# A change to a kernel

A Trainium2 kernel in raw Bass. Each change is traced through the code before it is run; then its result is given, and at the end why.

## The inputs

From the reference program:

~~~python
kernel_name = 'mk_sandwich_d1_jaxref_r4_cc52a4'
_drawn_inputs = setup_inputs
def setup_inputs(seed: int=0):
    np.random.seed(seed)
    _w = jnp.asarray
    def _L0_attn_setup():
        import jax, jax.numpy as jnp
        import numpy as np
        import math
        D_MODEL = 256
        NUM_HEADS = 16
        key = jax.random.key(seed)
        k1, k2, k3 = jax.random.split(key, 3)
        B, S = (2, 512)
        x = jax.random.normal(k1, (B, S, D_MODEL), dtype=jnp.float32)
        W_kqv = jax.random.normal(k2, (D_MODEL, 3 * D_MODEL), dtype=jnp.float32) * (1.0 / math.sqrt(D_MODEL))
        m = jax.random.normal(k3, (NUM_HEADS, 1, 1), dtype=jnp.float32)
        return {'x': x, 'W_kqv': W_kqv, 'm': m}
    _L0_attn_in = _L0_attn_setup()
    def _L0_ffn_setup():
        import jax, jax.numpy as jnp
        import numpy as np
        D_IN, D_HID = (256, 1024)
        def _ternary(key, shape):
            return jax.random.randint(key, shape, -1, 2).astype(jnp.float32)
        def _tlin(x, w, s):
            return jnp.einsum('bsi,oi->bso', x, w) * s
        key = jax.random.key(seed)
        ks = jax.random.split(key, 12)
        inv = lambda fan: 1.0 / np.sqrt(fan).astype(np.float32)
        return {'x': jax.random.normal(ks[0], (4, 512, D_IN), dtype=jnp.float32), 'w1_w': _ternary(ks[1], (D_HID, D_IN)), 'w1_s': jax.random.uniform(ks[2], (D_HID,), dtype=jnp.float32) * inv(D_IN), 'w2_w': _ternary(ks[3], (D_HID, D_IN)), 'w2_s': jax.random.uniform(ks[4], (D_HID,), dtype=jnp.float32) * inv(D_IN), 'h1_w': _ternary(ks[5], (D_HID, D_HID)), 'h1_s': jax.random.uniform(ks[6], (D_HID,), dtype=jnp.float32) * inv(D_HID), 'h2_w': _ternary(ks[7], (D_HID, D_HID)), 'h2_s': jax.random.uniform(ks[8], (D_HID,), dtype=jnp.float32) * inv(D_HID), 'w3_w': _ternary(ks[9], (D_IN, D_HID)), 'w3_s': jax.random.uniform(ks[10], (D_IN,), dtype=jnp.float32) * inv(D_HID)}
    _L0_ffn_in = _L0_ffn_setup()
    _d = {'L0_attn_x': _L0_attn_in['x'], 'L0_attn_W_kqv': _L0_attn_in['W_kqv'], 'L0_attn_m': _L0_attn_in['m'], 'L0_ffn_w1_w': _L0_ffn_in['w1_w'], 'L0_ffn_w1_s': _L0_ffn_in['w1_s'], 'L0_ffn_w2_w': _L0_ffn_in['w2_w'], 'L0_ffn_w2_s': _L0_ffn_in['w2_s'], 'L0_ffn_h1_w': _L0_ffn_in['h1_w'], 'L0_ffn_h1_s': _L0_ffn_in['h1_s'], 'L0_ffn_h2_w': _L0_ffn_in['h2_w'], 'L0_ffn_h2_s': _L0_ffn_in['h2_s'], 'L0_ffn_w3_w': _L0_ffn_in['w3_w'], 'L0_ffn_w3_s': _L0_ffn_in['w3_s']}
    _x0 = _d['L0_attn_x']
    _d['L0_attn_x'] = jax.random.normal(jax.random.fold_in(jax.random.key(seed), 1), (2, 2048, 256), dtype=_x0.dtype)
    del _x0
    return _d
def setup_inputs(seed=0):
    import zlib
    import numpy as np
    out = dict(_drawn_inputs(seed))
    spreads = {}
    factors = {}
    for name, (base, spread) in spreads.items():
        noise = np.random.default_rng([zlib.crc32(name.encode()), seed]).standard_normal(out[name].shape)
        drawn = base * np.exp(spread * noise) if base else spread * noise
        out[name] = jnp.asarray(drawn.astype(out[name].dtype))
    for name, factor in factors.items():
        out[name] = (out[name] * factor).astype(out[name].dtype)
    return out
~~~

## The kernel

This version passes the check below. Parts that the changes do not touch are left out, as marked.

~~~python
import concourse.bass as bass
from concourse import mybir
from contextlib import ExitStack
F32 = mybir.dt.float32
F32R = mybir.dt.float32r
BF16 = mybir.dt.bfloat16
ALU = mybir.AluOpType
ACT = mybir.ActivationFunctionType
AX = mybir.AxisListType
RMAX = bass.bass_isa.ReduceOp.max
B, S, D = 2, 2048, 256
H = 16
HD = D // H
HID = 1024
P = 128
TB = 512
NT = TB // P
BLOCKS = B * S // TB
QB = S // TB
ST = S // P
DC = D // P
HC = HID // P
GH = 4
HG = H // GH
GROUPS = B * HG
VW = 32
EPS = 1e-5
SCORE_SCALE = 1.0 / D ** 0.5
R_MIX = 3 * HD
R_CUT = R_MIX + 2 * QB
# ... lines 31 to 36 stand in the diff
        last = nc.vector.bn_stats(st[:, t, :], x_of(t))
    last.then_inc(done, 1)
    dve.wait_ge(done, base + 1)
    dve.sem_inc(done, 1)
    for t in range(NT):
        last = nc.vector.bn_aggr(mv[:, t, :], st[:, t, :])
    last.then_inc(done, 1)
def inverse_deviation(nc, pool, mv, tmp, rs, env, done, base):
    nc.gpsimd.tensor_tensor(tmp[:, :], mv[:, :, 1], env["eps"][:, :], ALU.add).then_inc(done, 1)
    pool.wait_ge(done, base + 1)
    nc.gpsimd.tensor_tensor(rs[:, :], tmp[:, :], env["neg_half"][:, :], ALU.pow).then_inc(done, 1)
def stage_projections(nc, env):
    consts, kst, qst, vs = env["consts"], env["kst"], env["qst"], env["vs"]
    x, w_kqv, m = env["x"], env["w_kqv"], env["m"]
    with ExitStack() as ctx:
        def sb(name, shape, dt=F32):
            return ctx.enter_context(nc.sbuf_tensor(f"qkv_{name}", shape, dt))
        def bank(name, shape=(P, TB)):
            return ctx.enter_context(nc.psum_tensor(f"qkv_{name}", list(shape), F32))
        def sem(name):
            return ctx.enter_context(nc.semaphore(f"qkv_{name}"))
        ident = consts[:, 0:P]
        sel = consts[:, 3 * P:3 * P + 8]
        w_raw = sb("w_raw", [P, DC, 3 * D])
        w_hi = sb("w_hi", [P, DC, 3 * D], F32R)
        w_lo = sb("w_lo", [P, DC, 3 * D], F32R)
        m_col = sb("m_col", [P, 1])
        m_hi = sb("m_hi", [P, 1], F32R)
        m_lo = sb("m_lo", [P, 1])
        m_a = sb("m_a", [P, QB])
        m_b = sb("m_b", [P, QB])
        m_wide = sb("m_wide", [P, QB, TB], F32R)
        xs = [sb(f"xs{u}", [P, NT, D]) for u in range(2)]
        xn = [sb(f"xn{u}", [P, NT, D]) for u in range(2)]
        st = [sb(f"st{u}", [P, NT, 6]) for u in range(2)]
        mv = [sb(f"mv{u}", [P, NT, 2]) for u in range(2)]
        tmp = [sb(f"tmp{u}", [P, NT]) for u in range(2)]
        rs = [sb(f"rs{u}", [P, NT]) for u in range(2)]
        xh = [sb(f"xh{u}", [P, DC, TB], F32R) for u in range(2)]
        xl = [sb(f"xl{u}", [P, DC, TB], F32R) for u in range(2)]
        kqh = [sb(f"kqh{u}", [P, 2 * DC, TB], F32R) for u in range(2)]
        kql = [sb(f"kql{u}", [P, 2 * DC, TB], F32R) for u in range(2)]
        vt = [sb(f"vt{u}", [P, NT, H, VW]) for u in range(2)]
# ... lines 80 to 86 stand in the diff
        m_done = sem("m_done")
        m_out = sem("m_out")
        stats = sem("stats")
        rstd = sem("rstd")
        xn_done = sem("xn_done")
        x_t = sem("x_t")
        xh_done = sem("xh_done")
        xl_done = sem("xl_done")
        kq_ps = sem("kq_ps")
        kqh_done = sem("kqh_done")
        kql_done = sem("kql_done")
        v_ps = sem("v_ps")
        v_done = sem("v_done")
        v_ones = sem("v_ones")
        stored = [sem(f"stored{u}") for u in range(2)]
        out_free = sem("out_free")
# ... lines 103 to 129 stand in the diff
                                                 part[u][:, chunk, :].bitcast(F32)).then_inc(stored[u], 16)
                        sp.wait_ge(v_done, 2 * g + 4)
# ... lines 132 to 140 stand in the diff
            nc.gpsimd.memset(env["neg_half"][:, :], -0.5).then_inc(half_done, 1)
            for u in range(2):
                pool.dma_start(xs[u][:, :, :], x_blocks[u]).then_inc(x_in[u], 16)
            pool.wait_ge(half_done, 1)
            def one(g, u, load):
                pool.wait_ge(stats, STATS * g + STATS)
                inverse_deviation(nc, pool, mv[u], tmp[u], rs[u], env, rstd, 2 * g)
                if load:
                    pool.wait_ge(xn_done, g + 1)
                    pool.dma_start(xs[u][:, :, :], x_blocks[g + 2]).then_inc(x_in[u], 16)
            with pool.Fori(0, BLOCKS // 2 - 1) as r:
                for u in range(2):
                    one(2 * r + u, u, True)
            for u in range(2):
                one(BLOCKS - 2 + u, u, False)
        @block.vector
        def _(dve):
            for u in range(2):
                last = nc.vector.memset(vt[u][:, :, :, :], 0.0)
            last.then_inc(v_ones, 1)
            dve.wait_ge(v_ones, 1)
            for u in range(2):
                last = nc.vector.memset(vt[u][:, :, :, HD:HD + 1], 1.0)
# ... lines 164 to 176 stand in the diff
            dve.wait_ge(m_done, 2)
            nc.vector.tensor_scalar(m_a[:, :], sel[:, 0:QB], m_hi[:, :].bitcast(F32), None, ALU.mult).then_inc(m_done, 1)
            dve.wait_ge(m_done, 3)
            nc.vector.scalar_tensor_tensor(m_b[:, :], sel[:, QB:2 * QB], m_lo[:, :], m_a[:, :], ALU.mult, ALU.add).then_inc(m_done, 1)
            dve.wait_ge(m_done, 4)
            nc.vector.tensor_copy(m_wide[:, :, :], m_b[:, :].unsqueeze(2).broadcast_to([P, QB, TB])).then_inc(m_done, 1)
            def find_stats(g, u):
                dve.wait_ge(x_in[u], 8 * (g - u) + 16)
                layernorm_stats(nc, dve, lambda t: xs[u][:, t, :], st[u], mv[u], stats, STATS * g)
            def normalise(g, u):
                dve.wait_ge(rstd, 2 * g + 2)
                for t in range(NT):
                    last = nc.vector.tensor_scalar(xn[u][:, t, :], xs[u][:, t, :], mv[u][:, t, 0:1], rs[u][:, t:t + 1],
                                                   ALU.subtract, ALU.mult)
                last.then_inc(xn_done, 1)
            def x_lo(g, u):
                for c in range(DC):
                    dve.wait_ge(xh_done, DC * g + c + 1)
                    nc.vector.tensor_tensor(xl[u][:, c, :], ps_x[c][:, :], xh[u][:, c, :].bitcast(F32), ALU.subtract).then_inc(xl_done, 1)
            def kq_lo(g, u, c):
                dve.wait_ge(kqh_done, 2 * DC * g + c + 1)
                nc.vector.scalar_tensor_tensor(kql[u][:, c, :], ps_kq[c][:, :], 1.0 if c < DC else SCORE_SCALE,
                                               kqh[u][:, c, :].bitcast(F32), ALU.mult, ALU.subtract).then_inc(kql_done, 1)
            def body(g, u, more):
                if more:
                    find_stats(g + 1, 1 - u)
                dve.wait_ge(out_free, g + 1)
                kq_lo(g, u, 0)
                if more:
                    normalise(g + 1, 1 - u)
                for c in range(1, 2 * DC):
                    kq_lo(g, u, c)
                if more:
                    x_lo(g + 1, 1 - u)
            find_stats(0, 0)
            normalise(0, 0)
            x_lo(0, 0)
            with dve.Fori(0, BLOCKS // 2 - 1) as r:
                for u in range(2):
                    body(2 * r + u, u, True)
            body(BLOCKS - 2, 0, True)
# ... lines 218 to 224 stand in the diff
            def x_hi(g, u):
                for c in range(DC):
                    act.wait_ge(x_t, DC * g + c + 1)
                    nc.scalar.activation(xh[u][:, c, :], ps_x[c][:, :], ACT.Copy).then_inc(xh_done, 1)
            def body(g, u, more):
                act.wait_ge(out_free, g + 1)
                for c in range(2 * DC):
                    act.wait_ge(kq_ps, 2 * DC * g + c + 1)
                    nc.scalar.activation(kqh[u][:, c, :], ps_kq[c][:, :], ACT.Copy,
                                         scale=1.0 if c < DC else SCORE_SCALE).then_inc(kqh_done, 1)
                if more:
                    x_hi(g + 1, 1 - u)
                for v in range(2):
                    act.wait_ge(v_ps, 2 * g + v + 1)
                    nc.scalar.activation(vt[u][:, 2 * v:2 * v + 2, :, 0:HD],
                                         ps_v[v][:, :, :].rearrange("p t (h d) -> p t h d", d=HD), ACT.Copy).then_inc(v_done, 1)
            x_hi(0, 0)
            with act.Fori(0, BLOCKS // 2 - 1) as r:
                for u in range(2):
                    body(2 * r + u, u, True)
            body(BLOCKS - 2, 0, True)
            body(BLOCKS - 1, 1, False)
        @block.tensor
        def _(pe):
            def turn(g, u):
# ... lines 250 to 263 left out
                                                    start=(n == 0), stop=(n == 3 * DC - 1))
                            n += 1
                    last.then_inc(kq_ps, 1)
                if more:
                    turn(g + 1, 1 - u)
                for v in range(2):
                    pe.wait_ge(v_done, 2 * g + v + 1)
                    for j in range(2):
                        n = 0
                        for k in range(DC):
                            for w, xx in ((w_hi, xh), (w_hi, xl), (w_lo, xh)):
                                last = nc.tensor.matmul(ps_v[v][:, j, :], xx[u][:, k, (2 * v + j) * P:(2 * v + j + 1) * P],
                                                        w[:, k, 2 * D:3 * D], start=(n == 0), stop=(n == 3 * DC - 1))
                                n += 1
                    last.then_inc(v_ps, 1)
            turn(0, 0)
            pe.wait_ge(w_lo_done, 1)
            with pe.Fori(0, BLOCKS // 2 - 1) as r:
                for u in range(2):
                    body(2 * r + u, u, True)
            body(BLOCKS - 2, 0, True)
            body(BLOCKS - 1, 1, False)
MAX_UNITS = [(t, p, c, e) for t in range(ST) for p in range(GH // 2) for c in range(t // NT + 1) for e in range(2)]
STEPS = [(i, j) for i in range(QB) for j in range(NT * (i + 1))]
PER_STEP = len(MAX_UNITS) // len(STEPS)
# ... lines 289 to 295 stand in the diff
def max_events(first, last):
    ends = [sum(GH * NT * (i + 1) for i in range(b + 1)) for b in range(QB)]
    out = []
    for at in range(first, last, PER_STEP):
        events = []
        for k in range(at, at + PER_STEP):
            events.append(("max", MAX_UNITS[k]))
            if k + 1 in ends:
                events.append(("finish", ends.index(k + 1)))
        if at in ends:
            events.append(("cut", ends.index(at)))
        out.append(events)
    return out
def prologue_schedule():
    return [(what, arg, 0) for events in max_events(0, LEAD) for what, arg in events]
def group_schedule(more):
    own, ahead = max_events(LEAD, len(MAX_UNITS)), max_events(0, LEAD)
    out = []
    for s, (i, j) in enumerate(STEPS):
        out.append(("scores", s, 0))
        if s < len(own):
            out += [(what, arg, 0) for what, arg in own[s]]
        else:
            if s == len(own):
                out.append(("cut", QB - 1, 0))
            if more:
                out += [(what, arg, 1) for what, arg in ahead[s - len(own)]]
        if s:
            if s - 1 == first_step(STEPS[s - 1][0]) and s > 1:
                out.append(("turn", STEPS[s - 1][0] - 1, 0))
            out.append(("values", s - 1, 0))
    return out + [("values", len(STEPS) - 1, 0), ("turn", QB - 1, 0)]
def ring_events(schedule):
    return [x for x in schedule if x[0] in ("max", "cut", "turn")]
UNITS_PROLOGUE = len(ring_events(prologue_schedule()))
UNITS_GROUP = len(ring_events(group_schedule(True)))
RING_START = RING + (-UNITS_PROLOGUE) % RING
assert UNITS_GROUP % RING == 0 and LEAD + len(STEPS) * PER_STEP == len(MAX_UNITS) + LEAD
# ... lines 334 to 340 stand in the diff
        def bank(name, shape=(P, TB)):
            return ctx.enter_context(nc.psum_tensor(f"att_{name}", list(shape), F32))
# ... lines 343 to 351 stand in the diff
        cut_hi = [sb(f"cut_hi{n}", [GH * NT, P], F32R) for n in range(2)]
        cut_lo = [sb(f"cut_lo{n}", [GH * NT, P], F32R) for n in range(2)]
        o_t = sb("o_t", [P, TB])
        inv = sb("inv", [P, NT * GH])
# ... lines 356 to 363 stand in the diff
        pv_done = sem("pv_done")
        o_copied = sem("o_copied")
        ring_ps = sem("ring_ps")
        ring_used = sem("ring_used")
        max_done = sem("max_done")
# ... lines 369 to 390 stand in the diff
                        continue
                    w = QB * (n + ahead) + i
                    sp.wait_ge(ring_used, q0 + k + 1)
                    if not (isinstance(w, int) and w == 0):
                        sp.wait_ge(cut_set, 16 * CUTS * w)
                    for h in range(GH):
                        p, base = h // 2, HALF * (h % 2)
                        for r, src in enumerate((cut_hi, cut_lo)):
                            row = base + R_CUT + r
                            sp.dma_start(qs[(u + ahead) % 2][p][row:row + 1, i * TB:(i + 1) * TB].bitcast(F32),
                                         src[i % 2][h * NT:(h + 1) * NT, :].bitcast(F32)).then_inc(cut_set, 16)
            cuts(prologue_schedule(), RING_START, 0, 0)
            with sp.Fori(0, GROUPS // 2 - 1) as r:
                for u in range(2):
                    cuts(group_schedule(True), q_of(2 * r + u), 2 * r + u, u)
            cuts(group_schedule(True), q_of(GROUPS - 2), GROUPS - 2, 0)
            cuts(group_schedule(False), q_of(GROUPS - 1), GROUPS - 1, 1)
        @block.scalar
        def _(act):
            act.sem_inc(exp_done, 2)
            act.sem_inc(o_copied, 1)
            def group(n, u, more):
# ... lines 413 to 419 stand in the diff
                        if p == 0:
                            act.wait_ge(pv_done, len(STEPS) * n + s + 1)
                        nc.scalar.activation(probs[s % P_SLOTS][:, 2 * p:2 * p + 2, skip:TB], ps_s[p][:, :, skip:TB],
                                             ACT.Exp).then_inc(exp_done, 1)
                    if s == first_step(i) and i > 0:
                        copy_out(n, i - 1)
                copy_out(n, QB - 1)
            def copy_out(n, i):
                last_step = first_step(i + 1) - 1
                act.wait_ge(pv_done, len(STEPS) * n + last_step + 1 + P_SLOTS)
                nc.scalar.activation(o_t[:, :], ps_o[:, :], ACT.Copy).then_inc(o_copied, 1)
            with act.Fori(0, GROUPS // 2 - 1) as r:
                for u in range(2):
                    group(2 * r + u, u, True)
            group(GROUPS - 2, 0, True)
            group(GROUPS - 1, 1, False)
        @block.vector
        def _(dve):
            dve.sem_inc(ring_used, RING_START)
            for n in range(2):
                nc.vector.memset(neg_max[n][:, GH:, :], 0.0)
            def run(schedule, q0, bank0, n, u):
                q = k = 0
                for what, arg, ahead in schedule:
# ... lines 444 to 446 left out
                    if what == "finish":
                        dve.wait_ge(ring_used, q)
                        nc.vector.tensor_reduce(neg_max[arg % 2][:, 0:GH, :], part_max[:, :, NT * arg:NT * (arg + 1), 0:arg + 1],
# ... lines 450 to 453 left out
                        t, p, c, e = arg
                        w = P * (t % NT + 1) if c == t // NT else TB
                        nc.vector.reduce_max(part_max[:, 2 * p + e, t, c:c + 1], ring[bank][:, 0:w], axis=AX.X).then_inc(ring_used, 1)
                    elif what == "cut":
                        nc.vector.tensor_copy(cut_hi[arg % 2][:, :], ring[bank][0:GH * NT, 0:P]).then_inc(cut_part, 1)
                        dve.wait_ge(cut_part, QB * (n + ahead) + arg + 1)
                        nc.vector.tensor_tensor(cut_lo[arg % 2][:, :], ring[bank][0:GH * NT, 0:P], cut_hi[arg % 2][:, :].bitcast(F32),
                                                ALU.subtract).then_inc(ring_used, 1)
                    else:
                        o = ring[bank][:, :].rearrange("p (g c) -> p g c", c=VW)
                        dve.wait_ge(ring_used, q)
                        nc.vector.reciprocal(inv[:, :], o[:, :, HD]).then_inc(inv_done, 1)
                        dve.wait_ge(inv_done, QB * n + arg + 1)
                        dst = att[:, bass.ds(n // HG * ST + NT * arg, NT), bass.ds(n % HG * (GH * HD), GH * HD)].rearrange("p t (h d) -> p t h d", d=HD)
                        nc.vector.tensor_tensor(dst, o[:, :, 0:HD].rearrange("p (t h) d -> p t h d", h=GH),
                                                inv[:, :].rearrange("p (t h) -> p t h", h=GH).unsqueeze(3).broadcast_to([P, NT, GH, HD]),
                                                ALU.mult).then_inc(ring_used, 1)
                    k += 1
            run(prologue_schedule(), RING_START, RING_START % RING, 0, 0)
            with dve.Fori(0, GROUPS // 2 - 1) as r:
                for u in range(2):
                    run(group_schedule(True), q_of(2 * r + u), 0, 2 * r + u, u)
            run(group_schedule(True), q_of(GROUPS - 2), 0, GROUPS - 2, 0)
            run(group_schedule(False), q_of(GROUPS - 1), 0, GROUPS - 1, 1)
# ... lines 478 to 484 stand in the diff
                    pe.wait_ge(cut_set, 16 * CUTS * (QB * n + i + 1))
                skip = max(0, (j - NT * i) * P)
                for p in range(2):
                    pe.wait_ge(exp_done, 2 * len(STEPS) * n + 2 * s + p + 1)
                    for e in range(2):
                        rows = slice(HALF * e, HALF * e + R_ALL)
                        last = nc.tensor.matmul(ps_s[p][:, e, skip:TB], ks[u][p][rows, j * P:(j + 1) * P],
                                                qs[u][p][rows, i * TB + skip:(i + 1) * TB], start=True, stop=j < NT * i)
                    if j >= NT * i:
                        for e in range(2):
                            last = nc.tensor.matmul(ps_s[p][:, e, skip:skip + P], env["ident_b"][:, :], env["mask_kq"][:, :],
                                                    start=False, stop=True)
                    last.then_inc(scores_ps, 1)
            def values(n, u, s):
                i, j = STEPS[s]
                skip = max(0, (j - NT * i) * P)
                pe.wait_ge(exp_done, 2 * len(STEPS) * n + 2 * s + 2 + 2)
                if j == 0:
                    pe.wait_ge(o_copied, QB * n + i + 1)
                for h in range(GH):
                    last = nc.tensor.matmul(ps_o[VW * h:VW * (h + 1), skip:TB], vg[u][:, j, VW * h:VW * (h + 1)],
                                            probs[s % P_SLOTS][:, h, skip:TB], start=(j == 0), stop=(j == NT * (i + 1) - 1))
                last.then_inc(pv_done, 1)
            def run(schedule, q0, bank0, n, u):
                k = 0
                for what, arg, ahead in schedule:
                    if what == "scores":
                        scores(n, u, arg)
                    elif what == "values":
                        values(n, u, arg)
                    elif what != "finish":
# ... lines 516 to 521 stand in the diff
                            pe.wait_ge(max_done, QB * (n + ahead) + arg + 1)
                            last = nc.tensor.transpose(ring[(bank0 + k) % RING][:, 0:P], neg_max[arg % 2][:, :, :].rearrange("p h t -> p (h t)"), ident)
                        else:
                            pe.wait_ge(o_copied, QB * n + arg + 2)
                            for t in range(NT):
                                last = nc.tensor.transpose(ring[(bank0 + k) % RING][:, t * P:(t + 1) * P], o_t[:, t * P:(t + 1) * P], ident)
                        last.then_inc(ring_ps, 1)
                        k += 1
            def max_unit(bank, arg, u):
                t, p, c, e = arg
                diagonal = c == t // NT
                w = P * (t % NT + 1) if diagonal else TB
                rows = slice(HALF * e, HALF * e + R_CUT)
                last = nc.tensor.matmul(bank[:, 0:w], qs[u][p][rows, t * P:(t + 1) * P],
                                        ks[u][p][rows, c * TB:c * TB + w], start=True, stop=not diagonal)
                if diagonal:
                    last = nc.tensor.matmul(bank[:, w - P:w], env["ident_b"][:, :], env["mask_qk"][:, :], start=False, stop=True)
                return last
# ... lines 540 to 545 stand in the diff
                for u in range(2):
                    run(group_schedule(True), q_of(2 * r + u), 0, 2 * r + u, u)
            run(group_schedule(True), q_of(GROUPS - 2), 0, GROUPS - 2, 0)
            run(group_schedule(False), q_of(GROUPS - 1), 0, GROUPS - 1, 1)
W_PIECE = HID
def weight_piece(src, hi, lo, o, n):
    chunks = src.shape[0] // P
    assert chunks * n == W_PIECE
    return src.rearrange("(c p) n -> p c n", p=P)[:, :, o:o + n], hi[:, :, o:o + n], lo[:, :, o:o + n], chunks
def staged(stage, n, chunks):
    return stage[n % 2][:, :].rearrange("p (c n) -> p c n", c=chunks)
def load_pieces(sp, pieces, stage, w_in, w_lo_done):
    for n, (src, _, _, chunks) in enumerate(pieces):
        if n >= 2:
            sp.wait_ge(w_lo_done, n - 1)
        sp.dma_start(staged(stage, n, chunks), src).then_inc(w_in[n % 2], 16)
def piece_hi(nc, act, pieces, stage, n, w_in, w_hi_done):
    _, hi, _, chunks = pieces[n]
    act.wait_ge(w_in[n % 2], 16 * (n // 2 + 1))
    nc.scalar.activation(hi, staged(stage, n, chunks), ACT.Copy).then_inc(w_hi_done, 1)
def piece_lo(nc, dve, pieces, stage, n, w_hi_done, w_lo_done):
    _, hi, lo, chunks = pieces[n]
    dve.wait_ge(w_hi_done, n + 1)
    nc.vector.tensor_tensor(lo, staged(stage, n, chunks), hi.bitcast(F32), ALU.subtract).then_inc(w_lo_done, 1)
def largest_low_part(nc, dve, lows, w_lo_done, pieces, low_max, done):
# ... lines 571 to 576 left out
def low_over_partitions(nc, pool, low_max, low_all, done, all_done):
    n = low_max.shape[1] - 1
# ... lines 579 to 599 left out
def stage_ffn_in(nc, env):
    x, att, x1, h2 = env["x"], env["att"], env["x1"], env["h2"]
    with ExitStack() as ctx:
        def sb(name, shape, dt=F32):
            return ctx.enter_context(nc.sbuf_tensor(f"fin_{name}", shape, dt))
        def bank(name, shape=(P, TB)):
            return ctx.enter_context(nc.psum_tensor(f"fin_{name}", list(shape), F32))
        def sem(name):
            return ctx.enter_context(nc.semaphore(f"fin_{name}"))
# ... lines 609 to 626 left out
        w_in = [sem(f"w_in{n}") for n in range(2)]
# ... lines 628 to 638 left out
        block = ctx.enter_context(nc.Block())
# ... lines 640 to 642 left out
        def _(sp):
            sp.dma_start(scales[:, :, :], env["scales"]).then_inc(s_in, 16)
            sp.dma_start(xs[:, :, :], x_blocks[0]).then_inc(x_in, 16)
            load_pieces(sp, pieces, stage, w_in, w_lo_done)
# ... lines 647 to 659 left out
            with sp.Fori(0, LAST - 1) as g:
# ... lines 661 to 667 left out
        def _(pool):
            def deviations(first, last):
                with pool.Fori(first, last) as k:
# ... lines 671 to 676 left out
        def _(act):
# ... lines 678 to 686 left out
            def body(g, last, first=False):
                for o in range(HC):
# ... lines 689 to 692 left out
                    if first:
                        piece_hi(nc, act, pieces, stage, LAYER1_PIECES + o, w_in, w_hi_done)
# ... lines 695 to 702 left out
            for n in range(LAYER1_PIECES):
                piece_hi(nc, act, pieces, stage, n, w_in, w_hi_done)
            x_parts(0)
            body(0, False, first=True)
            with act.Fori(1, LAST) as g:
# ... lines 708 to 710 left out
        def _(dve):
            dve.sem_inc(hf_done, 2)
            dve.sem_inc(hl_done, 2)
            def prepare(g, first=False):
                a = att[:, bass.ds(g * NT, NT), :]
# ... lines 716 to 758 left out
            with dve.Fori(1, LAST) as g:
# ... lines 760 to 764 left out
        def _(pe):
# ... lines 766 to 786 left out
            def blocks(exact):
                with pe.Fori(1, LAST) as g:
# ... lines 789 to 793 left out
def stage_ffn_out(nc, env):
    x1, h2, out = env["x1"], env["h2"], env["out"]
    with ExitStack() as ctx:
        def sb(name, shape, dt=F32):
            return ctx.enter_context(nc.sbuf_tensor(f"fout_{name}", shape, dt))
        def bank(name, shape=(P, TB)):
            return ctx.enter_context(nc.psum_tensor(f"fout_{name}", list(shape), F32))
        def sem(name):
            return ctx.enter_context(nc.semaphore(f"fout_{name}"))
# ... lines 803 to 817 left out
        w_in = [sem(f"v_in{n}") for n in range(2)]
# ... lines 819 to 826 left out
        block = ctx.enter_context(nc.Block())
# ... lines 828 to 830 left out
        def _(sp):
# ... lines 832 to 835 left out
            load_pieces(sp, pieces, stage, w_in, w_lo_done)
# ... lines 837 to 845 left out
            with sp.Fori(0, LAST) as g:
# ... lines 847 to 850 left out
        def _(pool):
            low_over_partitions(nc, pool, low_max, low_all, low_done, low_all_done)
            with pool.Fori(0, BLOCKS) as k:
# ... lines 854 to 856 left out
        def _(act):
# ... lines 858 to 866 left out
            def body(g, last, first=False):
                for o in range(HC):
                    if first:
                        piece_hi(nc, act, pieces, stage, o + 1, w_in, w_hi_done)
# ... lines 871 to 875 left out
                if first:
                    piece_hi(nc, act, pieces, stage, HC + 1, w_in, w_hi_done)
# ... lines 878 to 880 left out
            piece_hi(nc, act, pieces, stage, 0, w_in, w_hi_done)
            body(0, False, first=True)
            with act.Fori(1, LAST) as g:
# ... lines 884 to 886 left out
        def _(dve):
# ... lines 888 to 923 left out
            with dve.Fori(1, LAST) as g:
# ... lines 925 to 927 left out
        def _(pe):
            def body(g, exact):
                for o in range(HC):
                    pe.wait_ge(w_lo_done, o + 1)
                    pe.wait_ge(gelu_done, HC * g + o + 1)
                    dense_512(nc, ps_3[o % 4][:, :], h2h, h2l, ah, al, HC, o, exact,
                              ready=(lambda c: pe.wait_ge(al_done, HC // 2 * g + c // 2 + 1)) if o == 0 else None).then_inc(l3_ps, 1)
                pe.wait_ge(w_lo_done, len(pieces))
                pairs = passes(w3h, w3l, bh, bl, exact)
                for t in range(NT):
                    pe.wait_ge(y_done, NT * g + t + 1)
                    n = 0
                    for c in range(HC):
                        if t == 0:
                            pe.wait_ge(bl_done, HC * g + c + 3)
                        for w, a in pairs:
                            last = nc.tensor.matmul(ps_y[t][:, 0:D], a[:, c, t * P:(t + 1) * P], w[:, c, :],
                                                    start=(n == 0), stop=(n == len(pairs) * HC - 1))
                            n += 1
                    last.then_inc(y_ps, 1)
            def blocks(exact):
                with pe.Fori(1, BLOCKS) as g:
                    body(g, exact)
            body(0, False)
            by_weights(pe, low_all, low_all_done, blocks)
# ... lines 953 to 960 stand in the diff
    with (
        nc.sbuf_tensor("consts", [P, 3 * P + 8], F32) as consts,
        nc.sbuf_tensor("ident_b", [P, P], BF16) as ident_b,
        nc.sbuf_tensor("mask_kq", [P, P], BF16) as mask_kq,
        nc.sbuf_tensor("mask_qk", [P, P], BF16) as mask_qk,
        nc.sbuf_tensor("neg_half", [P, NT], F32) as neg_half,
        nc.sbuf_tensor("eps", [P, NT], F32) as eps,
    ):
# ... lines 969 to 976 stand in the diff
        stage_ffn_out(nc, env)
def kernel(**inputs):
    import numpy as np
    import concourse.bacc as bacc
    from concourse import mybir as _mybir
    from concourse.bass_utils import run_bass_kernel_spmd
    get = {k.removeprefix("L0_"): np.asarray(v) for k, v in inputs.items()}
    consts = np.zeros((P, 3 * P + 8), np.float32)
    consts[:, 0:P] = np.eye(P)
    consts[:, P:2 * P] = np.tril(np.full((P, P), MASK), -1)
    consts[:, 2 * P:3 * P] = np.triu(np.full((P, P), MASK), 1)
    consts[:, 3 * P:] = np.tile(np.eye(8), (P // 8, 1))
    ramp = np.ones((2 * QB + 2, S), np.float32)
    for i in range(QB):
        ramp[i] = ramp[QB + i] = np.arange(S) - (TB * i + TB // 2)
    turned = {k: np.ascontiguousarray(get[f"ffn_{k}_w"].T) for k in ("w1", "w2", "h1", "h2", "w3")}
    scales = np.stack([get[f"ffn_{k}_s"].reshape(HC, P).T for k in ("w1", "w2", "h1", "h2")], 1)
    arrays = dict(x=get["attn_x"], w_kqv=get["attn_W_kqv"], m=get["attn_m"], w1=turned["w1"], w2=turned["w2"], h1=turned["h1"],
                  h2w=turned["h2"], w3=turned["w3"], scales=scales, s3=get["ffn_w3_s"], consts_in=consts, ramp_in=ramp)
    arrays = {f"in_{k}": np.ascontiguousarray(v) for k, v in arrays.items()}
    nc = bacc.Bacc("TRN2", target_bir_lowering=False, num_devices=1)
    args = [nc.dram_tensor(k, v.shape, _mybir.dt.from_np(v.dtype), kind="ExternalInput").ap() for k, v in arrays.items()]
    args.append(nc.dram_tensor("out_0", (B, S, D), F32, kind="ExternalOutput").ap())
    build(nc, *args)
    return run_bass_kernel_spmd(nc, [arrays], core_ids=[0]).results[0]["out_0"]
~~~

## The check

Each version is built for the chip and then run in the instruction-level simulator with its race detector on. The run must end, and the outputs must be finite and agree with the reference within bounds. A version can fail by a data race, a semaphore race, a deadlock, NaN or inf, wrong values, a read of memory that it has not written, or a refusal by the build. The simulator fills memory that was never written with NaN and refuses most reads of bytes that still belong to an earlier tile.

## Change 1, to the kernel above

~~~diff
--- before.py
+++ after.py
@@ -31,6 +31,24 @@
 R_ALL = R_CUT + 2
 HALF = 64
 MASK = -1.0e30
+LOADS = 4 * GH + 2
+RAMPS = GH
+def load_ramp(eng, env, u):
+    for h in range(GH):
+        row = HALF * (h % 2) + R_MIX
+        eng.dma_start(env["ks"][u][h // 2][row:row + 2 * QB + 2, :].bitcast(F32), env["ramp_r"][:, :].bitcast(F32)).then_inc(env["ramp_set"][u], 16)
+def load_group(eng, env, n, u):
+    kst, qst, vs, loaded = env["kst"], env["qst"], env["vs"], env["loaded"][u]
+    for h in range(GH):
+        k, q, base = env["ks"][u][h // 2], env["qs"][u][h // 2], HALF * (h % 2)
+        eng.dma_start(k[base:base + HD, :].bitcast(F32), kst[n * GH + h, 0:HD, :]).then_inc(loaded, 16)
+        eng.dma_start(k[base + HD:base + R_MIX, :].bitcast(F32), kst[n * GH + h, :, :]).then_inc(loaded, 16)
+        eng.dma_start(q[base:base + HD, :].bitcast(F32), qst[n * GH + h, HD:2 * HD, :]).then_inc(loaded, 16)
+        eng.dma_start(q[base + HD:base + R_CUT, :].bitcast(F32), qst[n * GH + h, :, :]).then_inc(loaded, 16)
+    for half in range(2):
+        rows = slice(half * S // 2, (half + 1) * S // 2)
+        eng.dma_start(env["vg"][u][:, half * ST // 2:(half + 1) * ST // 2, :],
+                      vs[n, rows, :].rearrange("(t p) c -> p t c", p=P)).then_inc(loaded, 16)
 STATS = 3
 def layernorm_stats(nc, dve, x_of, st, mv, done, base):
     for t in range(NT):
@@ -80,7 +98,10 @@
         ps_x = [bank(f"ps_x{c}") for c in range(DC)]
         ps_kq = [bank(f"ps_kq{c}") for c in range(2 * DC)]
         ps_v = [bank(f"ps_v{c}", (P, 2, D)) for c in range(2)]
+        ramp = sb("ramp", [2 * QB + 2, S])
         w_in = sem("w_in")
+        ramp_in = sem("ramp_in")
+        ramp_done = sem("ramp_done")
         x_in = [sem(f"x_in{u}") for u in range(2)]
         w_hi_done = sem("w_hi_done")
         w_lo_done = sem("w_lo_done")
@@ -103,27 +124,29 @@
         half_done = sem("half_done")
         block = ctx.enter_context(nc.Block())
         x_blocks = x.rearrange("b (i t p) d -> (b i) p t d", p=P, t=NT)
-        STORES = 2 * 3 * DC + HG
+        STORES = 2 * 2 * DC + HG
         @block.sync
         def _(sp):
             sp.dma_start(consts[:, :], env["consts_in"]).then_inc(w_in, 16)
             sp.dma_start(w_raw[:, :, :], w_kqv.rearrange("(c p) n -> p c n", p=P)).then_inc(w_in, 16)
             sp.dma_start(m_col[:, :], m.rearrange("h a b -> h (a b)").unsqueeze(1).broadcast_to([H, 8, 1])).then_inc(w_in, 16)
-            sp.dma_start(env["ramp"][:, :], env["ramp_in"]).then_inc(w_in, 16)
+            sp.dma_start(ramp[:, :], env["ramp_in"]).then_inc(ramp_in, 16)
             sp.sem_inc(out_free, 2)
+            sp.wait_ge(ramp_done, 1)
+            load_ramp(sp, env, 0)
             sp.wait_ge(m_done, 5)
             for b in range(B):
-                sp.dma_start(qst[b * H:(b + 1) * H, R_MIX:R_CUT, :],
+                sp.dma_start(qst[b * H:(b + 1) * H, 2 * HD:, :],
                              m_wide[:, :, :].rearrange("p i q -> p (i q)").bitcast(F32)).then_inc(m_out, 16)
-            with sp.Fori(0, B) as b:
+            def store_batch(b):
                 with sp.Fori(0, QB // 2) as ii:
                     for u in range(2):
-                        g = 4 * b + 2 * ii + u
+                        g = QB * b + 2 * ii + u
                         sp.wait_ge(kql_done, 2 * DC * g + 4 * DC)
                         cols = bass.ds(ii * 2 * TB + u * TB, TB)
                         for c in range(DC):
-                            heads = bass.ds(b * H + c * (P // HD), P // HD)
-                            for stack, src in ((kst, (kqh, kqh, kql)), (qst, (kqh, kql, kqh))):
+                            heads = slice(b * H + c * (P // HD), b * H + (c + 1) * (P // HD))
+                            for stack, src in ((kst, (kqh, kql)), (qst, (kql, kqh))):
                                 chunk = c if stack is kst else DC + c
                                 for k, part in enumerate(src):
                                     sp.dma_start(stack[heads, k * HD:(k + 1) * HD, cols],
@@ -132,9 +155,13 @@
                         for hg in range(HG):
                             dst = vs[b * HG + hg, cols, :].rearrange("(t p) c -> p t c", p=P)
                             sp.dma_start(dst, vt[u][:, :, hg * GH:(hg + 1) * GH, :].rearrange("p t h c -> p t (h c)")).then_inc(stored[u], 16)
-                        sp.wait_ge(stored[u], 16 * STORES * (2 * b + ii + 1))
+                        sp.wait_ge(stored[u], 16 * STORES * (b * QB // 2 + ii + 1))
                         sp.sem_inc(out_free, 1)
+            store_batch(0)
             sp.wait_ge(m_out, 16 * B)
+            load_group(sp, env, 0, 0)
+            for b in range(1, B):
+                store_batch(b)
         @block.gpsimd
         def _(pool):
             nc.gpsimd.memset(env["eps"][:, :], EPS)
@@ -164,13 +191,14 @@
             last.then_inc(v_ones, 1)
             dve.sem_inc(xl_done, DC)
             dve.sem_inc(kql_done, 2 * DC)
-            dve.wait_ge(w_in, 64)
+            dve.wait_ge(w_in, 48)
             dve.wait_ge(w_hi_done, 1)
             nc.vector.tensor_tensor(w_lo[:, :, :], w_raw[:, :, :], w_hi[:, :, :].bitcast(F32), ALU.subtract).then_inc(w_lo_done, 1)
             nc.vector.tensor_copy(env["ident_b"][:, :], ident)
             nc.vector.tensor_copy(env["mask_kq"][:, :], consts[:, P:2 * P])
             nc.vector.tensor_copy(env["mask_qk"][:, :], consts[:, 2 * P:3 * P])
-            nc.vector.tensor_copy(env["ramp_r"][:, :], env["ramp"][:, :])
+            dve.wait_ge(ramp_in, 16)
+            nc.vector.tensor_copy(env["ramp_r"][:, :], ramp[:, :]).then_inc(ramp_done, 1)
             nc.vector.tensor_copy(m_hi[:, :], m_col[:, :]).then_inc(m_done, 1)
             dve.wait_ge(m_done, 1)
             nc.vector.tensor_tensor(m_lo[:, :], m_col[:, :], m_hi[:, :].bitcast(F32), ALU.subtract).then_inc(m_done, 1)
@@ -218,7 +246,7 @@
             body(BLOCKS - 1, 1, False)
         @block.scalar
         def _(act):
-            act.wait_ge(w_in, 64)
+            act.wait_ge(w_in, 48)
             nc.scalar.activation(w_hi[:, :, :], w_raw[:, :, :], ACT.Copy).then_inc(w_hi_done, 1)
             act.wait_ge(v_ones, 2)
             act.sem_inc(v_done, 2)
@@ -289,7 +317,6 @@
 LEAD = 80
 RING = 3
 P_SLOTS = 4
-LOADS = 2 * GH + 2
 CUTS = 2 * GH
 def first_step(i):
     return NT * i * (i + 1) // 2
@@ -334,7 +361,7 @@
 def q_of(n):
     return RING_START + UNITS_PROLOGUE + UNITS_GROUP * n
 def stage_attention(nc, env):
-    kst, qst, vs, att = env["kst"], env["qst"], env["vs"], env["att"]
+    att, loaded, ramp_set = env["att"], env["loaded"], env["ramp_set"]
     with ExitStack() as ctx:
         def sb(name, shape, dt=F32):
             return ctx.enter_context(nc.sbuf_tensor(f"att_{name}", shape, dt))
@@ -343,9 +370,10 @@
         def sem(name):
             return ctx.enter_context(nc.semaphore(f"att_{name}"))
         ident = env["consts"][:, 0:P]
-        ks = [[sb(f"ks{u}{p}", [P, S], F32R) for p in range(2)] for u in range(2)]
-        qs = [[sb(f"qs{u}{p}", [P, S], F32R) for p in range(2)] for u in range(2)]
-        vg = [sb(f"vg{u}", [P, ST, GH * VW]) for u in range(2)]
+        for name, shape, dt in (("ks", [P, S], F32R), ("qs", [P, S], F32R)):
+            env[name].append([sb(f"{name}1{p}", shape, dt) for p in range(2)])
+        env["vg"].append(sb("vg1", [P, ST, GH * VW]))
+        ks, qs, vg = env["ks"], env["qs"], env["vg"]
         probs = [sb(f"probs{n}", [P, GH, TB]) for n in range(P_SLOTS)]
         part_max = sb("part_max", [P, GH, ST, QB])
         neg_max = [sb(f"neg_max{n}", [P, P // NT, NT]) for n in range(2)]
@@ -356,8 +384,6 @@
         ps_s = [bank(f"ps_s{p}", (P, 2, TB)) for p in range(2)]
         ring = [bank(f"ring{n}") for n in range(RING)]
         ps_o = bank("ps_o")
-        ramp_set = sem("ramp_set")
-        loaded = [sem(f"loaded{u}") for u in range(2)]
         cut_set = sem("cut_set")
         scores_ps = sem("scores_ps")
         exp_done = sem("exp_done")
@@ -369,22 +395,9 @@
         cut_part = sem("cut_part")
         inv_done = sem("inv_done")
         block = ctx.enter_context(nc.Block())
-        def loads(eng, n, u):
-            for h in range(GH):
-                p, base = h // 2, HALF * (h % 2)
-                eng.dma_start(ks[u][p][base:base + R_MIX, :].bitcast(F32), kst[n * GH + h]).then_inc(loaded[u], 16)
-                eng.dma_start(qs[u][p][base:base + R_CUT, :].bitcast(F32), qst[n * GH + h]).then_inc(loaded[u], 16)
-            for half in range(2):
-                eng.dma_start(vg[u][:, half * ST // 2:(half + 1) * ST // 2, :],
-                              vs[n, half * S // 2:(half + 1) * S // 2, :].rearrange("(t p) c -> p t c", p=P)).then_inc(loaded[u], 16)
         @block.sync
         def _(sp):
-            for u in range(2):
-                for p in range(2):
-                    for e in range(2):
-                        row = HALF * e + R_MIX
-                        sp.dma_start(ks[u][p][row:row + 2 * QB + 2, :].bitcast(F32), env["ramp_r"][:, :].bitcast(F32)).then_inc(ramp_set, 16)
-            loads(sp, 0, 0)
+            load_ramp(sp, env, 1)
             def cuts(schedule, q0, n, u):
                 for k, (what, i, ahead) in enumerate(ring_events(schedule)):
                     if what != "cut":
@@ -413,7 +426,7 @@
                 for s, (i, j) in enumerate(STEPS):
                     if s == 1 and more:
                         act.wait_ge(pv_done, len(STEPS) * n + P_SLOTS)
-                        loads(act, n + 1, 1 - u)
+                        load_group(act, env, n + 1, 1 - u)
                     skip = max(0, (j - NT * i) * P)
                     for p in range(2):
                         act.wait_ge(scores_ps, 2 * len(STEPS) * n + 2 * s + p + 1)
@@ -478,7 +491,6 @@
         @block.tensor
         def _(pe):
             pe.sem_inc(pv_done, P_SLOTS)
-            pe.wait_ge(ramp_set, 16 * 8)
             def scores(n, u, s):
                 i, j = STEPS[s]
                 if j == 0:
@@ -516,6 +528,7 @@
                         pe.wait_ge(ring_used, q0 + k - RING + 1)
                         if what == "max":
                             if arg == MAX_UNITS[0] and ahead:
+                                pe.wait_ge(ramp_set[1 - u], 16 * RAMPS)
                                 pe.wait_ge(loaded[1 - u], load_count(n + 1, 1 - u))
                             last = max_unit(ring[(bank0 + k) % RING], arg, (u + ahead) % 2)
                         elif what == "cut":
@@ -540,6 +553,7 @@
             def load_count(n, u):
                 return 8 * LOADS * (n - u) + 16 * LOADS
             pe.sem_inc(ring_ps, RING_START)
+            pe.wait_ge(ramp_set[0], 16 * RAMPS)
             pe.wait_ge(loaded[0], 16 * LOADS)
             run(prologue_schedule(), RING_START, RING_START % RING, 0, 0)
             with pe.Fori(0, GROUPS // 2 - 1) as r:
@@ -953,8 +967,8 @@
 def build(nc, x, w_kqv, m, w1, w2, h1, h2w, w3, scales, s3, consts_in, ramp_in, out):
     env = dict(x=x, w_kqv=w_kqv, m=m, w1=w1, w2=w2, h1=h1, h2w=h2w, w3=w3, scales=scales, s3=s3, out=out,
                consts_in=consts_in, ramp_in=ramp_in)
-    env["kst"] = nc.dram_tensor("kst", [B * H, R_MIX, S], F32).ap()
-    env["qst"] = nc.dram_tensor("qst", [B * H, R_CUT, S], F32).ap()
+    env["kst"] = nc.dram_tensor("kst", [B * H, 2 * HD, S], F32).ap()
+    env["qst"] = nc.dram_tensor("qst", [B * H, 2 * HD + 2 * QB, S], F32).ap()
     env["vs"] = nc.dram_tensor("vs", [GROUPS, S, GH * VW], F32).ap()
     env["x1"] = nc.dram_tensor("x1", [BLOCKS, P, NT, D], F32).ap()
     env["h2"] = nc.dram_tensor("h2", [BLOCKS, P, HC, TB], F32).ap()
@@ -969,8 +983,13 @@
         env.update(consts=consts, ident_b=ident_b, mask_kq=mask_kq, mask_qk=mask_qk, neg_half=neg_half, eps=eps)
         with nc.sbuf_tensor("att", [P, BLOCKS * NT, D], F32) as att:
             env["att"] = att
-            with nc.sbuf_tensor("ramp", [2 * QB + 2, S], F32) as ramp, nc.sbuf_tensor("ramp_r", [2 * QB + 2, S], F32R) as ramp_r:
-                env.update(ramp=ramp, ramp_r=ramp_r)
+            with ExitStack() as ctx:
+                env["ramp_r"] = ctx.enter_context(nc.sbuf_tensor("ramp_r", [2 * QB + 2, S], F32R))
+                for name in ("ks", "qs"):
+                    env[name] = [[ctx.enter_context(nc.sbuf_tensor(f"{name}0{p}", [P, S], F32R)) for p in range(2)]]
+                env["vg"] = [ctx.enter_context(nc.sbuf_tensor("vg0", [P, ST, GH * VW], F32))]
+                for name in ("loaded", "ramp_set"):
+                    env[name] = [ctx.enter_context(nc.semaphore(f"{name}{u}")) for u in range(2)]
                 stage_projections(nc, env)
                 stage_attention(nc, env)
             stage_ffn_in(nc, env)
~~~

### Trace

1. Hunks in order.
 - Global `LOADS` is moved up and becomes 18; new global `RAMPS = 4`; new `load_ramp` and `load_group` address ks, qs, vg, ramp_r and the semaphores loaded[u] and ramp_set[u] through env.
 - Projections: local `ramp`, semaphores ramp_in and ramp_done; w_in gets three DMAs; `STORES` changes; the mix rows go to `2 * HD:`; `store_batch(b)` runs over Python b; group 0 is loaded between batches.
 - Vector and scalar: w_in waits become 48; the ramp copy waits on ramp_in and raises ramp_done.
 - Attention: only the u=1 halves of ks, qs, vg are allocated; `load_ramp(sp, env, 1)`; PE waits are split per u.
 - build: kst has 32 rows, qst 40; ramp_r, ks0, qs0, vg0 and four semaphores stand in an outer ExitStack.

2. Do the operands still match row for row? HD=16, QB=4, R_MIX=48, R_CUT=56, R_ALL=58. kst stores `(kqh, kql)`: rows 0–15 k_hi, 16–31 k_lo. The load puts `kst[..., 0:HD, :]` at ks rows 0–15 and all 32 rows at 16–47: k_hi, k_hi, k_lo. qst stores `(kql, kqh)`: rows 0–15 q_lo, 16–31 q_hi, 32–39 mix. The load puts 16–31 at qs rows 0–15 and all 40 at 16–55: q_hi, q_lo, q_hi, mix. The products are hi·hi, hi·lo, lo·hi, and the mix rows 48–55 face ramp rows 48–55. The old `(kqh, kqh, kql)` and `(kqh, kql, kqh)` gave the same stacks. Each DMA has equal shapes: 16, 32, 16 and 40 rows of 2048.

3. The mix store: `qst[b * H:(b + 1) * H, 2 * HD:, :]` is 16×8×2048, and m_wide is 128 partitions × 2048. 16·8=128, so the order (head, row) is kept.

4. Store counts. Per block on one u: 2 chunks × 2 stacks × 2 parts = 8, plus HG=4 gives 12; `2 * 2 * DC + HG` is 12. The wait `16 * STORES * (b * QB // 2 + ii + 1)`: b=0, ii=0 gives 192, ii=1 gives 384; b=1, ii=1 gives 768, matching four rounds per u. g runs 0..3 for b=0 and 4..7 for b=1. heads is slice 0:8, 8:16, then 16:24, 24:32.

5. Can `load_group(sp, env, 0, 0)` read DRAM not yet written? It reads heads 0–3 of kst and qst over all S, and vs[0]. Batch 0's stores were waited on at 384 for both stored semaphores, the full totals. The mix rows are covered by `sp.wait_ge(m_out, 16 * B)`, both DMAs in full. The DMA page says a full increment means the data has landed, so ordering on SP's waits is sound. Batch 1's stores, which can run beside the load, touch heads 16–31 and vs[4..7]: disjoint.

6. Is there a cycle at the start? SP issues three w_in DMAs and the ramp DMA, adds 2 to out_free, then waits ramp_done. Scalar needs w_in 48, met by those three; vector needs w_in 48 and w_hi_done, then ramp_in 16, then raises ramp_done on the copy itself. No member of that chain waits on SP's later work. m_done reaches 5 afterwards and SP goes on. The PE's first turn is partly in left-out lines (250–263); a w_in wait there, if any, is not visible. out_free increments come inside store_batch as before; the m_out wait and the loads depend only on issued DMAs.

7. Ramp bytes: ramp is written by DMA, then read after `dve.wait_ge(ramp_in, 16)`. ramp_r is read by SP after ramp_done 1, in both stages, since the same SP stream passed that wait. ramp's own memory is freed after the projections; its DMA and its reader are both finished through those semaphores. Rows 48–57 and 112–121 of ks[u][0] and ks[u][1] are filled by four DMAs of ten rows: 64 counts, the value of `16 * RAMPS`.

8. Space in projections, where growth is 40 KiB. Outer: consts 1568, ident and masks 768, neg_half and eps 32, att 32768, ramp_r 8192, ks0 16384, qs0 16384, vg0 8192: 84288. Inner: w_* 18432, m small 44, m_wide 8192, xs 8192, xn 8192, st to rs 320, xh 8192, xl 8192, kqh 16384, kql 16384, vt 16384, ramp 8192: 117100. The sum is 201388 bytes. The Trainium skill's SBUF page gives about 208 KiB usable, 212992 bytes, so about 11 KiB remain. Attention shrinks by 8 KiB, since ramp no longer stands around it.

9. PE side in attention. Removed `pe.wait_ge(ramp_set, 16 * 8)` covered both halves. Group 0: `pe.wait_ge(ramp_set[0], 16 * RAMPS)` and `loaded[0]` at 288 = 16·18 stand before the prologue's max units. Group 1's first read of ks1 is the ahead unit MAX_UNITS[0] in group 0, which waits ramp_set[1] and loaded[1] at load_count(1,1)=288. Group 2: load_count(2,0) = 8·18·2+288 = 576; group 7: 8·18·6+288 = 1152 = four loads. All later reads, scores with R_ALL rows included, follow these on PE.

10. Can an early load of another group fill those counts? Scalar loads group 2 into u=0 only after pv_done 40+4 with its 4 added at the start, meaning all 40 value steps of group 0, long after PE passed 288. That wait also orders the overwrite of ks0, qs0 and vg0 behind their readers.

11. ks1 may reuse projection memory, but every projection DMA on it was waited: w_in, stores, m_out, x_in, ramp_in. The group 0 load may still be in flight at the block's end, yet its destination and semaphore lie in the outer stack. Cut DMAs write rows 56–57, outside the load's 0–55, and ramp goes to ks, not qs.

12. New names: `env["vg"]`, `env["loaded"]`, `env["ramp_set"]` are set before stage_projections; `.append` makes index 1 before any use of it. GH is defined above LOADS. DMA endpoints are SBUF and DRAM only, same byte type after bitcast.

13. Forecast: no fault is found in the printed lines. The riskiest access is the group 0 load, closed by the stored waits at 384 and `sp.wait_ge(m_out, 16 * B)`; batch 1's stores beside it are disjoint from what it reads. What remains open is the left-out PE lines and the SBUF margin. A pass is expected.

Verdict before the run: it passes the check (chance of passing: 88 in 100).

### Result

The version passed the check.

## Why change 1 passed

A near version deadlocked:

~~~text
DeadlockException: Deadlock detected!
simulate(): machine quiescent with 8 timeline(s) still parked — deadlock:
  The program has branches, so an instruction said to be still to come may never run.
  Core 0: DVE is stuck at I-472 (EventSemaphore, just before kernel.py:196): qkv_w_in (Sem104) is 48 and must be >= 64. Everything found on this core that adds to it has run; SP I-54 (DMACopy, kernel.py:132) is the last in program order.
[cut]
~~~

From that version to this one:

~~~diff
--- before.py
+++ after.py
@@ -192,5 +192,5 @@
             dve.sem_inc(xl_done, DC)
             dve.sem_inc(kql_done, 2 * DC)
-            dve.wait_ge(w_in, 64)
+            dve.wait_ge(w_in, 48)
             dve.wait_ge(w_hi_done, 1)
             nc.vector.tensor_tensor(w_lo[:, :, :], w_raw[:, :, :], w_hi[:, :, :].bitcast(F32), ALU.subtract).then_inc(w_lo_done, 1)
~~~

The change moves the ramp load off w_in: `sp.dma_start(ramp[:, :], env["ramp_in"]).then_inc(ramp_in, 16)`. Three DMAs still raise w_in, for consts, w_raw and m_col, so its total is 3 · 16 = 48. A wait left at 64 can never be met. Both waits were changed to `w_in, 48`, and the ramp copy has its own `dve.wait_ge(ramp_in, 16)`.

The near version kept 64 on the vector engine. Its message says so: qkv_w_in "is 48 and must be >= 64", and everything found that adds to it has run. The one differing line is that wait. By the code, DVE would then never reach the ramp copy that raises ramp_done, and SP would hold at `sp.wait_ge(ramp_done, 1)`; the cut message does not print the other parked timelines.

The other risk is the early `load_group(sp, env, 0, 0)`. It reads heads 0–3 and vs[0]. On SP it follows `store_batch(0)`, whose last waits want 16 · 12 · 2 = 384 on each stored semaphore, and `sp.wait_ge(m_out, 16 * B)`. Those are full totals, and the DMA page says data has landed at the full increment. Batch 1 writes heads 16–31 and vs[4] to vs[7], so it does not touch what the load reads.

The trace in hindsight. The forecast was right. Step 6 decided it: three increments of 16 meet both waits of 48, and the ramp has its own semaphore. That is the place where the near version hung. Steps 4 and 5 close the early load, with 12 stores per block and 384 per semaphore after batch 0. The space sum of 201388 bytes, the load counts 288, 576 and 1152, and the 64 ramp counts all recount. Step 6 left one doubt, a possible w_in wait in the left-out PE lines; the run ended, so no such wait blocked it. The SBUF margin named in step 13 is settled by the build. How the chip behaves is not run.

To carry over. When a DMA is moved from a shared semaphore to its own, recount the increments left on the old one and check the wait on every engine that uses it. Also check that the moved buffer's reader waits on the new semaphore.
